# A change to a kernel

A Trainium2 kernel in Tile for eight cores. Each change is traced through the code before it is run; then its result is given, and at the end why.

## The inputs

From the reference program:

~~~python
kernel_name = 'mk_macaron_d2_jaxref_r8_62f761'
~~~

The reference program's inputs, by name, type and shape, before any split over the cores:

~~~text
L0_attn_x: bfloat16 [4, 512, 128]
L0_attn_qkv_w: bfloat16 [3072, 128]
L0_attn_out_w: bfloat16 [128, 1024]
L0_attn_bias_p: bfloat16 [16, 1, 1]
L0_attn_bias_a: bfloat16 [16, 1, 1]
L0_attn_rope_freqs: bfloat16 [32]
L0_ffn_gate_w: bfloat16 [32, 128]
L0_ffn_gate_b: bfloat16 [32]
L0_ffn_w1: bfloat16 [32, 129, 512]
L0_ffn_w2: bfloat16 [32, 513, 128]
L1_attn_Wq: bfloat16 [128, 128]
L1_attn_Wk: bfloat16 [128, 128]
L1_attn_Wv: bfloat16 [128, 128]
L1_attn_Wo: bfloat16 [128, 128]
L1_ffn_w_gate: bfloat16 [352, 128]
L1_ffn_w_up: bfloat16 [352, 128]
L1_ffn_w_down: bfloat16 [128, 352]
~~~

## The kernel

This version passes the check below. Parts that the changes do not touch are left out, as marked.

~~~python
import numpy as np
import concourse.bass as bass
from concourse import mybir
BF = mybir.dt.bfloat16
F32 = mybir.dt.float32
FR = mybir.dt.float32r
F16 = mybir.dt.float16
I32 = mybir.dt.int32
A = mybir.AluOpType
AF = mybir.ActivationFunctionType
AX = mybir.AxisListType
G = [list(range(8))]
EPS = 1e-5
MAGIC = 1.5 * 2.0**22
RTIE = 1.0 + 2.0**-21
def input_shard_spec():
    e8 = ("core_a", "core_b", "hbm")
    return {
        "L0_attn_x": (("core_a", "core_b"), None, None),
        "L0_attn_out_w": (None, "hbm"),
        "L0_attn_bias_p": ("hbm", None, None),
        "L0_attn_bias_a": ("hbm", None, None),
# ... lines 23 to 28 left out
    }
def _consts():
    r8 = np.sqrt(np.float64(8.0))
    slopes = np.array([2.0 ** (-0.5 * (i + 1)) for i in range(16)])
# ... lines 33 to 49 left out
def kernel(tc, ins, outs):
    nc = tc.nc
    out = outs[0]
    V, S, T, P = nc.vector, nc.scalar, nc.tensor, nc.gpsimd
# ... lines 54 to 60 left out
    with contextlib.ExitStack() as es:
        cp = es.enter_context(tc.sbuf_pool(name="const", bufs=1))
        wp = es.enter_context(tc.sbuf_pool(name="work", bufs=1))
        ps_sc = es.enter_context(tc.psum_pool(name="ps_sc", bufs=2))
        ps_acc = es.enter_context(tc.psum_pool(name="ps_acc", bufs=1))
        ps_mm = es.enter_context(tc.psum_pool(name="ps_mm", bufs=1))
        def ct(shape, dt, name):
            return cp.tile(shape, dt, name=name)
        mmc = [0]
        def mm_tile(name="mm", dt=F32, slot=None):
            if slot is None:
                slot = mmc[0] % 2
                mmc[0] += 1
            return ps_mm.tile([128, 512 if dt == F32 else 1024], dt, name=name, tag="mm%d" % slot)
        def act_tables(set_id, ap):
            S.add_instruction(
                mybir.InstLoadActFuncSet(
                    act_func_set_id=set_id, name=nc.get_next_instruction_name(),
                    ins=[S.lower_ap(ap)], outs=[S.lower_ap(ap)],
                )
            )
        xb = ct([128, 4, 128], BF, "xb")
        nc.sync.dma_start(out=xb[:], in_=ins["L0_attn_x"][0].rearrange("(t p) d -> p t d", p=128))
        cst = ct([128, 260], F32, "cst")
        S.dma_start(out=cst[:], in_=cst_d.ap())
        ident = cst[:, 0:128]
        gwb = ct([32, 128], BF, "gwb")
        nc.sync.dma_start(out=gwb[:], in_=ins["L0_ffn_gate_w"][:, :])
        w1 = ins["L0_ffn_w1"]
        w2 = ins["L0_ffn_w2"]
        w1sb = ct([128, 4, 512], BF, "w1sb")
        nc.sync.dma_start(out=w1sb[:], in_=w1[:, 0:128, :].rearrange("e d j -> d e j"))
        b1sb = ct([1, 4, 512], BF, "b1sb")
# ... lines 94 to 99 left out
        wqkv = ct([128, 3, 4, 128], BF, "wqkv")
# ... lines 101 to 105 left out
        owb = ct([128, 4, 128], BF, "owb")
        nc.sync.dma_start(out=owb[:], in_=ins["L0_attn_out_w"][:, :].rearrange("d (t f) -> d t f", f=128))
        pa = ct([128, 2, 8], BF, "pa")
# ... lines 109 to 111 left out
        frb = ct([128, 1], BF, "frb")
# ... lines 113 to 115 left out
        P.dma_start(out=augq[:], in_=aug_d.ap()[bass.ds(half, 1)].rearrange("a p c -> (a p) c"))
# ... lines 117 to 132 left out
        identb = ct([128, 128], BF, "identb")
        P.tensor_copy(identb[:], ident)
        epsc = ct([128, 1], F32, "epsc")
        V.memset(epsc[:], EPS)
        onesz = ct([1, 16], BF, "onesz")
        P.memset(onesz[:], 0.0)
        P.memset(onesz[:, 0:8], 1.0)
        ones8 = ct([1, 8], BF, "ones8")
        P.memset(ones8[:], 1.0)
        x32 = ct([128, 4, 128], F32, "x32")
        V.tensor_copy(x32[:], xb[:])
        def layernorm(x, nt, xn):
            st = wp.tile([128, nt, 6], F32, name="lnst", tag="lnst")
            mv = wp.tile([128, nt, 2], F32, name="lnmv", tag="lnmv")
            for t in range(nt):
                V.bn_stats(st[:, t, :], x[:, t, :])
            for t in range(nt):
                V.bn_aggr(mv[:, t, :], st[:, t, :])
            rs = wp.tile([128, nt], F32, name="lnrs", tag="lnrs")
            S.activation(rs[:], mv[:, :, 1], AF.Ln, bias=epsc[:, 0:1])
            S.activation(rs[:], rs[:], AF.Exp, scale=-0.5)
            for t in range(nt):
                V.tensor_scalar(xn[:, t, :], x[:, t, :], mv[:, t, 0:1], rs[:, t : t + 1], A.subtract, A.mult)
        def transpose_split(xn, nt, xh, xl):
            ps = mm_tile("xT")
            for t in range(nt):
                T.transpose(ps[:, t * 128 : t * 128 + 128], xn[:, t, :], ident)
            S.copy(xh, ps[:, 0 : nt * 128])
            V.tensor_tensor(xl, ps[:, 0 : nt * 128], xh, A.subtract)
        def quant(x, nb, np_, dst, floor, tag):
            big = tag == "w"
            am = wp.tile([np_, nb], F32, name="qam", tag=tag + "am")
            V.tensor_reduce(am[:], x, AX.X, A.max, apply_absolute_value=True)
            sc = wp.tile([np_, nb], F32, name="qsc", tag=tag + "sc")
            V.tensor_scalar(sc[:], am[:], 1.0 / 6.0, floor, A.mult, A.max)
            rs = wp.tile([np_, nb], F32, name="qrs", tag=tag + "rs")
            V.tensor_scalar(rs[:], sc[:], RTIE, None, A.mult)
            V.reciprocal(rs[:], rs[:])
            xn = wp.tile([np_, nb, 16], F32, name="qxn", tag="qr0" if big else tag + "xn", bufs=2 if big else 1)
            V.tensor_tensor(xn[:], x, rs[:].unsqueeze(2).to_broadcast([np_, nb, 16]), A.mult)
            c = wp.tile([np_, nb, 16], F32, name="qc", tag="qr1" if big else tag + "c", bufs=2 if big else 1)
# ... lines 174 to 178 left out
        gwT = ct([128, 32], BF, "gwT")
        def prep_gate():
            ps = mm_tile("gwps", BF)
            T.transpose(ps[:, 0:32], gwb[:], identb[0:32, 0:32])
            V.tensor_copy(gwT[:], ps[:, 0:32])
        def moe(xn, xh, xl, idx):
            lg = mm_tile("lg")
            T.matmul(lg[0:32, :], gwT[:], xh, start=True, stop=False)
            T.matmul(lg[0:32, :], gwT[:], xl, start=False, stop=True)
            v8 = wp.tile([32, 8], F32, name="v8", tag="v8")
            V.max(v8[:], lg[0:32, :])
            nm = wp.tile([32, 1], F32, name="nm", tag="nm")
            V.tensor_scalar(nm[:], v8[:, 0:1], -1.0, None, A.mult)
            ex = wp.tile([32, 512], F32, name="ex", tag="ex")
            sm = wp.tile([32, 1], F32, name="sm", tag="sm")
            S.activation(ex[:], lg[0:32, :], AF.Exp, bias=nm[:, 0:1], accum_out=sm[:])
            mk = wp.tile([32, 512], F32, name="mk", tag="mk")
            V.tensor_scalar(mk[:], lg[0:32, :], v8[:, 7:8], None, A.is_ge)
            rs = wp.tile([32, 1], F32, name="mrs", tag="mrs")
            V.reciprocal(rs[:], sm[:])
            M = wp.tile([32, 512], F32, name="M", tag="M")
            V.scalar_tensor_tensor(M[:], ex[:], rs[:, 0:1], mk[:], A.mult, A.mult)
            mt = mm_tile("mt")
            for t in range(4):
                T.transpose(mt[:, t * 32 : t * 32 + 32], M[:, t * 128 : t * 128 + 128], ident[0:32, 0:32])
            MT = wp.tile([128, 4, 32], F32, name="MT", tag="MT")
            V.tensor_copy(MT[:].rearrange("p t e -> p (t e)"), mt[:, 0:128])
            mg = mm_tile("mg")
            for t in range(4):
                T.matmul(mg[:, 0:32], xn[:, t, :], MT[:, t, :], start=(t == 0), stop=(t == 3))
            ms = wp.tile([128, 8, 4], F32, name="ms", tag="ms")
            V.tensor_copy(ms[:].rearrange("p a b -> p (a b)"), mg[:, 0:32])
            mr = wp.tile([128, 8, 4], F32, name="mr", tag="mr")
            with tc.collective(replica_groups=G, shared_outs=[mr[:]], sems=1) as cc:
                inc = cc.remote_dma_broadcast_einops(mr[:], ms[:], remote_sem=cc.sems[0], rearrange="R P S F -> S P R F")
                cc.wait_inc(cc.sems[0], inc, acquire=[mr[:]])
            mhl = wp.tile([128, 4, 2, 8], F16, name="mhl", tag="mhl")
            mre = mr[:].rearrange("p r e -> p e r")
            V.tensor_copy(mhl[:, :, 0, :], mre)
            V.tensor_tensor(mhl[:, :, 1, :], mre, mhl[:, :, 0, :], A.subtract)
            hp = mm_tile("hp")
            for ec in range(16):
                T.matmul(
                    hp[:, ec * 16 : ec * 16 + 16], b1sb[:, ec // 4, (ec % 4) * 128 : (ec % 4) * 128 + 128], onesz[:],
                    start=(ec == 0), stop=False, skip_group_check=True,
                )
            for ec in range(16):
                e, c = ec // 4, ec % 4
                T.matmul(
                    hp[:, ec * 16 : ec * 16 + 16], w1sb[:, e, c * 128 : c * 128 + 128],
                    mhl[:, e].rearrange("p a b -> p (a b)"), start=False, stop=(ec == 15), skip_group_check=True,
                )
            hs = wp.tile([128, 16, 8], F32, name="hs", tag="hs")
            V.tensor_reduce(hs[:], hp[:, 0:256].rearrange("p (a l r) -> p a r l", l=2, r=8), AX.X, A.add)
            hg = wp.tile([128, 16, 8], F32, name="hg", tag="hg")
            S.activation(hg[:], hs[:], AF.Gelu)
            act_tables(6, hg[0:1, 0, 0:1])
            hh = wp.tile([128, 2, 16, 8], F16, name="hh", tag="hh")
            V.tensor_copy(hh[:, 0], hg[:])
            V.tensor_tensor(hh[:, 1], hg[:], hh[:, 0], A.subtract)
            op = mm_tile("op")
            T.matmul(op[0:8, :], ones8[:], b2sb[:].rearrange("o e d -> o (e d)"), start=True, stop=False, skip_group_check=True)
            for e in range(4):
                for c in range(4):
                    for l in range(2):
                        T.matmul(
                            op[0:8, e * 128 : e * 128 + 128], hh[:, l, e * 4 + c, :], w2sb[:, e, c, :],
                            start=False, stop=(e == 3 and c == 3 and l == 1), skip_group_check=True,
                        )
            osb = wp.tile([8, 512], F32, name="osb", tag="osb")
            V.tensor_copy(osb[:], op[0:8, :])
            oall = wp.tile([32, 128], F32, name="oall", tag="oall")
            with tc.collective(replica_groups=G, shared_outs=[oall[:]], sems=1) as cc:
# ... lines 252 to 254 left out
                cc.wait_inc(cc.sems[0], inc, acquire=[oall[:]])
            return M, oall
        pos = ct([128, 512], F32, "pos")
        P.iota(pos[:], [[1, 512]], base=0, channel_multiplier=0, allow_small_or_imprecise_dtypes=True)
        frq = ct([128, 1], F32, "frq")
        V.tensor_copy(frq[:], frb[:])
        ang = wp.tile([128, 512], F32, name="ang", tag="ta", bufs=2)
        V.tensor_scalar(ang[:], pos[:], frq[:, 0:1], None, A.mult)
        nn = wp.tile([128, 512], F32, name="nn", tag="tb", bufs=2)
        V.tensor_scalar(nn[:], ang[:], float(1 / (2 * np.pi)), 1.5 * 2.0**23, A.mult, A.add)
        V.tensor_scalar(nn[:], nn[:], 1.5 * 2.0**23, None, A.subtract)
        C1 = 6.28125
        C2 = float(2 * np.pi - C1)
        V.scalar_tensor_tensor(ang[:], nn[:], -C1, ang[:], A.mult, A.add)
        V.scalar_tensor_tensor(ang[:], nn[:], -C2, ang[:], A.mult, A.add)
        V.tensor_scalar(nn[:], ang[:], float(np.pi / 2), float(-2 * np.pi), A.is_gt, A.mult)
        V.scalar_tensor_tensor(nn[:], ang[:], float(np.pi / 2), nn[:], A.add, A.add)
        PI = 3.1415925
        V.tensor_scalar(ang[:], ang[:], PI, -PI, A.min, A.max)
        V.tensor_scalar(nn[:], nn[:], PI, -PI, A.min, A.max)
        cosT = ct([128, 512], F32, "cosT")
        sinT = ct([128, 512], F32, "sinT")
        S.activation(cosT[:], nn[:], AF.Sin)
        S.activation(sinT[:], ang[:], AF.Sin)
        V.tensor_scalar(sinT[:], sinT[:], cst[:, 256:257], None, A.mult)
        act_tables(6, sinT[0:1, 0:1])
        prep_gate()
        xn = ct([128, 4, 128], F32, "xn")
        xh = ct([128, 512], F16, "xh")
        xl = ct([128, 512], F16, "xl")
        layernorm(x32, 4, xn)
        transpose_split(xn, 4, xh[:], xl[:])
        M, oall = moe(xn, xh[:], xl[:], 0)
        yp = mm_tile("yp")
        for t in range(4):
            T.matmul(yp[:, t * 128 : t * 128 + 128], M[:, t * 128 : t * 128 + 128], oall[:], start=True, stop=True)
        xf = x32[:].rearrange("p t d -> p (t d)")
        V.scalar_tensor_tensor(xf, yp[:], 0.5, xf, A.mult, A.add)
        wT = ct([128, 3, 512], BF, "wT")
        wR = ct([128, 2, 512], BF, "wR")
        for j in range(3):
            ps = mm_tile("wtp", BF)
            for t in range(4):
                T.transpose(ps[:, t * 128 : t * 128 + 128], wqkv[:, j, t, :], identb[:])
            S.copy(wT[:, j, :], ps[:, 0:512])
            if j < 2:
                src = ps[:, 0:512].rearrange("p (h two f) -> p h two f", two=2, f=32)
                dst = wR[:, j, :].rearrange("p (h two f) -> p h two f", two=2, f=32)
                S.copy(dst[:, :, 0, :], src[:, :, 1, :])
                S.copy(dst[:, :, 1, :], src[:, :, 0, :])
        owT = ct([128, 4, 128], F32, "owT")
        ps = mm_tile("owp", BF)
        for t in range(4):
            T.transpose(ps[:, t * 128 : t * 128 + 128], owb[:, t, :], identb[:])
        S.copy(owT[:].rearrange("p t d -> p (t d)"), ps[:, 0:512])
        pac = ct([128, 2, 8], F32, "pac")
        V.tensor_scalar(pac[:], pa[:], 0.01, None, A.max)
        V.tensor_scalar(pac[:, 0, :], pac[:, 0, :], -8.0, None, A.mult)
        dist = wp.tile([128, 896], F32, name="dist", tag="ee", bufs=3)
        P.iota(dist[:], [[1, 896]], base=-384, channel_multiplier=-1, allow_small_or_imprecise_dtypes=True)
        S.activation(dist[:], dist[:], AF.Abs)
        Lt = wp.tile([128, 8, 896], F32, name="Lt", tag="lt")
        for h in range(8):
            S.activation(Lt[:, h, :], dist[:], AF.Ln, scale=pac[:, 1, h : h + 1], bias=1.0)
            V.tensor_scalar(Lt[:, h, :], Lt[:, h, :], pac[:, 0, h : h + 1], None, A.mult)
        Et = wp.tile([128, 8, 512], F32, name="Et", tag="every")
        for h in range(0, 8, 2):
            S.activation(Et[:, h : h + 2, :], Lt[:, h : h + 2, 256:768], AF.Exp, scale=0.125)
        VH = ct([128, 4, 8, 128], FR, "VH")
        onesf = ct([128, 128], F32, "onesf")
        P.memset(onesf[:], 1.0)
        for t in range(4):
            P.tensor_copy(VH[:, t, :, 64:128], onesf[:, 0:64].unsqueeze(1).to_broadcast([128, 8, 64]))
        gs = ct([128, 2], F32, "gs")
        for j in range(2):
            gp = mm_tile("gram")
            for t in range(4):
                w_ = wT[:, j, t * 128 : t * 128 + 128]
                T.matmul(gp[:, t * 128 : t * 128 + 128], w_, w_, start=True, stop=True)
            gj = wp.tile([128, 512], F32, name="gj", tag="ta", bufs=2)
            S.activation(gj[:], gp[:], AF.Square, accum_out=gs[:, j : j + 1])
        gp = mm_tile("gram")
        T.matmul(gp[:, 0:2], onesf[:], gs[:], start=True, stop=True)
        g2 = ct([128, 2], F32, "g2")
        V.tensor_copy(g2[:], gp[:, 0:2])
        uns = ct([128, 1], F32, "uns")
        V.tensor_scalar(uns[:], g2[:, 0:1], g2[:, 1:2], float(30.0**4 / 2.0**16), A.mult, A.is_ge)
        unsi = ct([128, 1], I32, "unsi")
        V.tensor_copy(unsi[:], uns[:])
        safe8 = ct([128, 1], F32, "safe8")
        V.tensor_scalar(safe8[:], uns[:], -0.125, 0.125, A.mult, A.add)
        layernorm(x32, 4, xn)
        transpose_split(xn, 4, xh[:], xl[:])
        VL = wp.tile([128, 4, 8, 64], FR, name="VL", tag="vl8")
        for t in range(4):
            vp = mm_tile("vp")
            T.matmul(vp[:], xh[:, t * 128 : t * 128 + 128], wT[:, 2, :], start=True, stop=False)
            T.matmul(vp[:], xl[:, t * 128 : t * 128 + 128], wT[:, 2, :], start=False, stop=True)
            vv = vp[:].rearrange("p (h f) -> p h f", f=64)
            S.copy(VH[:, t, :, 0:64], vv)
            V.tensor_tensor(VL[:, t], vv, VH[:, t, :, 0:64].bitcast(F32), A.subtract)
        oT = wp.tile([128, 4, 512], F32, name="oT", tag="big8")
        def project(pr):
            rot = []
            for j in range(2):
                tt = []
                for w_, tab in ((wT, cosT), (wR, sinT)):
                    p_ = mm_tile("qa", slot=0)
                    T.matmul(p_[:], w_[:, j, pr * 128 : pr * 128 + 128], xh[:], start=True, stop=True)
                    t_ = wp.tile([128, 512], F32, name="ta", tag="ta", bufs=2)
                    V.tensor_tensor(t_[:], p_[:], tab[:], A.mult)
                    tt.append(t_)
                qr = wp.tile([128, 512], FR, name="qr%d" % j, tag="qr%d" % j, bufs=2)
                P.tensor_tensor(qr[:], tt[0][:], tt[1][:], A.add)
                rot.append(qr)
            return rot
        def attn0(true_max):
            yp = mm_tile("yo", slot=1)
            rot = project(0)
            for pr in range(4):
                q_, k_ = rot
                if true_max:
                    mrow = wp.tile([1, 2, 512], F32, name="mrow", tag="rc")
                    mcol = wp.tile([128, 2, 4], F32, name="mcol", tag="mcol")
                    for i in range(2):
                        for t in range(4):
                            sc = ps_sc.tile([128, 2, 512], F32, name="scm", tag="sc")
                            T.matmul(
                                sc[:, 0, :], q_[64 * i : 64 * i + 64, t * 128 : t * 128 + 128], k_[64 * i : 64 * i + 64, :],
                                start=True, stop=True, tile_position=(64 * i, 0),
                            )
                            zz = wp.tile([128, 2, 512], F32, name="zm", tag="ee", bufs=3)
                            V.tensor_tensor(zz[:, 0, :], sc[:, 0, :], Lt[:, 2 * pr + i, 384 - 128 * t : 896 - 128 * t], A.add)
                            V.tensor_reduce(mcol[:, i, t : t + 1], zz[:, 0, :], AX.X, A.max, negate=True)
                            mp = mm_tile("mp", slot=0)
                            T.transpose(mp[0:1, 0:128], mcol[:, i, t : t + 1], ident)
                            V.tensor_copy(mrow[:, i, t * 128 : t * 128 + 128], mp[0:1, 0:128])
                acc = ps_acc.tile([128, 2, 512], F32, name="acc", tag="acc")
                for kt in range(4):
                    sc = ps_sc.tile([128, 2, 512], F32, name="sc", tag="sc")
                    for i in range(2):
                        T.matmul(
                            sc[:, i, :], k_[64 * i : 64 * i + 64, kt * 128 : kt * 128 + 128], q_[64 * i : 64 * i + 64, :],
                            start=True, stop=not true_max, tile_position=(64 * i, 0), skip_group_check=true_max,
                        )
                        if true_max:
                            T.matmul(sc[:, i, :], onesf[0:1, :], mrow[:, i, :], start=False, stop=True, skip_group_check=True)
                    zz = wp.tile([128, 2, 512], F32, name="zz", tag="ee", bufs=3)
                    pt = wp.tile([128, 2, 512], FR, name="pt", tag="pt", bufs=3)
                    if kt == 1 and not true_max:
                        S.activation(zz[:], sc[:], AF.Exp, scale=safe8[:, 0:1])
                        P.tensor_tensor(pt[:], zz[:], Et[:, 2 * pr : 2 * pr + 2, :], A.mult)
                    else:
                        V.tensor_tensor(zz[:], sc[:], Lt[:, 2 * pr : 2 * pr + 2, 384 - 128 * kt : 896 - 128 * kt], A.add)
                        S.activation(pt[:], zz[:], AF.Exp, scale=0.125 if true_max else safe8[:, 0:1])
                    if kt == 1 and pr < 3:
                        rot = project(pr + 1)
                    for i in range(2):
                        h = 2 * pr + i
                        T.matmul(acc[:, i, :], VH[:, kt, h, :], pt[:, i, :], start=(kt == 0), stop=False, skip_group_check=True)
                        T.matmul(acc[0:64, i, :], VL[:, kt, h, :], pt[:, i, :], start=False, stop=(kt == 3), skip_group_check=True)
                rc = wp.tile([64, 2, 512], F32, name="rc", tag="rc")
                S.activation(rc[:], acc[64:128], AF.Ln)
                S.activation(rc[:], rc[:], AF.Exp, scale=-1.0)
                for i in range(2):
                    V.tensor_tensor(oT[64 * i : 64 * i + 64, pr, :], acc[0:64, i, :], rc[:, i, :], A.mult)
                for t in range(4):
                    T.matmul(
                        yp[:, t * 128 : t * 128 + 128], oT[:, pr, t * 128 : t * 128 + 128], owT[:, pr, :],
                        start=(pr == 0 and t == 0), stop=(pr == 3), skip_group_check=True,
                    )
            V.tensor_copy(ysb[:], yp[:])
        ysb = wp.tile([128, 512], F32, name="ysb", tag="ysb")
        attn0(False)
        flag = nc.values_load(unsi[0:1, 0:1], min_val=0, max_val=1)
        with tc.If(flag > 0):
            attn0(True)
        def add_full(every):
            V.tensor_tensor(xf, xf, every[:, bass.ds(bat * 2, 1), :].rearrange("p a f -> p (a f)"), A.add)
            V.tensor_tensor(xf, xf, every[:, bass.ds(bat * 2 + 1, 1), :].rearrange("p a f -> p (a f)"), A.add)
        def pair_sum(parts, dst_fn):
            every = wp.tile([128, 8, 512], F32, name="every", tag="every")
            with tc.collective(replica_groups=G, shared_outs=[every[:]], sems=1) as cc:
                inc = cc.remote_dma_broadcast_einops(every[:], parts, remote_sem=cc.sems[0], repeat="R p f -> S p R f")
                cc.wait_inc(cc.sems[0], inc, acquire=[every[:]])
            dst_fn(every)
        pair_sum(ysb[:], add_full)
# ... lines 442 to 454 left out
        for j in range(2):
            wf = wp.tile([88, 4, 128], F32, name="wf", tag="ta", bufs=2)
            P.tensor_copy(wf[:], wgu[:, j])
            wqz = wp.tile([88, 4, 128], F32, name="wqz", tag="tb", bufs=2)
# ... lines 459 to 468 left out
        KI = (128, 128, 96)
        ps = mm_tile("wdp")
# ... lines 471 to 475 left out
        def ffn():
            layernorm(xo, 2, xno)
            xq = wp.tile([128, 2, 128], F32, name="xq", tag="xq")
# ... lines 479 to 482 left out
            xqT = wp.tile([128, 256], F32, name="xqTs", tag="xqTs")
            S.copy(xqT[:], xp[:, 0:256])
            yp = ps_acc.tile([128, 2, 512], F32, name="ffy", tag="acc")[:, 0, :]
            for t in range(2):
                gu = ps_sc.tile([128, 2, 512], F32, name="gu", tag="sc")
                for j in range(2):
                    T.matmul(gu[:, j, 0:352], xqT[:, t * 128 : t * 128 + 128], wguT[:, j, :], start=True, stop=True)
                th = wp.tile([128, 352], F32, name="th", tag="th")
                S.activation(th[:], gu[:, 0, 0:352], AF.Tanh, scale=0.5)
                h = wp.tile([128, 352], F32, name="h", tag="h")
                V.scalar_tensor_tensor(h[:], th[:], 1.0, gu[:, 0, 0:352], A.add, A.mult)
                V.tensor_tensor(h[:], h[:], gu[:, 1, 0:352], A.mult)
                hq = wp.tile([128, 352], F32, name="hq", tag="hq")
# ... lines 496 to 499 left out
                hqT = wp.tile([128, 3, 128], F32, name="hqTs", tag="hqTs")
# ... lines 501 to 518 left out
        l1b = wp.tile([128, 7168], F32, name="l1b", tag="lt")
# ... lines 520 to 532 left out
        xall = wp.tile([128, 8, 512], F16, name="xall", tag="every")
# ... lines 534 to 551 left out
        zsb = wp.tile([128, 512], F32, name="zsb", tag="ysb")
        yT = wp.tile([128, 2, 512], F32, name="yT", tag="vl8")
        qk1 = wp.tile([128, 2, 2, 512], F32, name="qk1", tag="big8")
# ... lines 555 to 560 left out
        for g in range(2):
            aa = ps_acc.tile([128, 2, 512], F32, name="aa", tag="acc")
            ao, as_ = aa[:, 0, :], aa[:, 1, :]
            for kt in range(4):
                q0 = kt * 128
                for hp_ in range(2):
                    sc = ps_sc.tile([128, 2, 512], F32, name="sc1", tag="sc")
# ... lines 568 to 577 left out
                    p1 = wp.tile([128, 2, 512], F32, name="p1", tag="ee", bufs=3)
# ... lines 579 to 589 left out
            rc = wp.tile([128, 512], F32, name="rc1", tag="rc")
# ... lines 591 to 596 left out
        V.tensor_copy(zsb[:], zp[:])
        def add_own(every):
            ev = every[:].rearrange("p r (t d) -> p (r t) d", d=128)
            for a in range(2):
                V.tensor_tensor(xo[:], xo[:], ev[:, bass.ds(bat * 8 + 4 * a + half * 2, 2), :], A.add)
# ... lines 602 to 605 left out
        oall_ = wp.tile([128, 8, 256], BF, name="oall_", tag="every")
# ... lines 607 to 616 left out
~~~

## The check

Each version is built for the chip and then run in the instruction-level simulator with its race detector on. The run must end, and the outputs must be finite and agree with the reference within bounds. A version can fail by a data race, a semaphore race, a deadlock, NaN or inf, wrong values, a read of memory that it has not written, or a refusal by the build. The simulator fills memory that was never written with NaN and refuses most reads of bytes that still belong to an earlier tile. Tile gives a tile its slot at its first write; tiles of one tag take their slots in the order in which the code first writes them, while other ready work may be reordered; a deadlock over slots is found when the kernel is built. The race detector takes semaphore waits and drains, with what follows from them, as order. Queue order serves between TensorE's matmuls and transposes, except in the row-tile case below; on another engine it does not order a compute instruction's write after an earlier compute instruction's read, whatever the distance. It also counts as data races, when nothing orders them, two engines on one PSUM bank and 32-partition quadrant, reads included; two matmuls from different row tiles of one tiling mode into one bank and quadrant; and two Pool instructions in which different Q7 cores both read or both write the same 16 partitions, the cores being counted from each operand's start partition. A wait on an engine's compute instruction covers its earlier compute instructions. Most reads of SBUF or PSUM bytes last written under another tensor's name are refused, padding included.

## Change 1, to the kernel above

~~~diff
--- before.py
+++ after.py
@@ -79,6 +79,13 @@
                     ins=[S.lower_ap(ap)], outs=[S.lower_ap(ap)],
                 )
             )
+        ET = mybir.EngineType
+        es.enter_context(tc.manual_schedule(engines={ET.PE, ET.Activation, ET.DVE, ET.Pool}))
+        fillers = []
+        def F(n=1):
+            for _ in range(n):
+                if fillers:
+                    fillers.pop(0)()
         xb = ct([128, 4, 128], BF, "xb")
         nc.sync.dma_start(out=xb[:], in_=ins["L0_attn_x"][0].rearrange("(t p) d -> p t d", p=128))
         cst = ct([128, 260], F32, "cst")
@@ -139,6 +146,96 @@
         P.memset(onesz[:, 0:8], 1.0)
         ones8 = ct([1, 8], BF, "ones8")
         P.memset(ones8[:], 1.0)
+        hg6 = ct([1, 1], F32, "hg6")
+        V.memset(hg6[:], 0.0)
+        act_tables(6, hg6[:])
+        onesf = ct([128, 128], F32, "onesf")
+        V.memset(onesf[:], 1.0)
+        pos = ct([128, 512], F32, "pos")
+        P.iota(pos[:], [[1, 512]], base=0, channel_multiplier=0, allow_small_or_imprecise_dtypes=True)
+        dist = wp.tile([128, 896], F32, name="dist", tag="ee", bufs=3)
+        P.iota(dist[:], [[1, 896]], base=-384, channel_multiplier=-1, allow_small_or_imprecise_dtypes=True)
+        pac = ct([128, 2, 8], F32, "pac")
+        frq = ct([128, 1], F32, "frq")
+        cosT = ct([128, 512], F32, "cosT")
+        sinT = ct([128, 512], F32, "sinT")
+        Lt = wp.tile([128, 8, 896], F32, name="Lt", tag="lt")
+        Et = wp.tile([128, 8, 512], F32, name="Et", tag="every")
+        VH = ct([128, 4, 8, 128], FR, "VH")
+        wT = ct([128, 3, 512], BF, "wT")
+        wR = ct([128, 2, 512], BF, "wR")
+        owT = ct([128, 4, 128], F32, "owT")
+        ang = wp.tile([128, 512], F32, name="ang", tag="ta", bufs=2)
+        nn = wp.tile([128, 512], F32, name="nn", tag="tb", bufs=2)
+        RB = 1.5 * 2.0**23
+        C1 = 6.28125
+        C2 = float(2 * np.pi - C1)
+        PI = 3.1415925
+        ropes = [
+            lambda: V.tensor_copy(frq[:], frb[:]),
+            lambda: V.tensor_scalar(ang[:], pos[:], frq[:, 0:1], None, A.mult),
+            lambda: V.tensor_scalar(nn[:], ang[:], float(1 / (2 * np.pi)), RB, A.mult, A.add),
+            lambda: V.tensor_scalar(nn[:], nn[:], RB, None, A.subtract),
+            lambda: V.scalar_tensor_tensor(ang[:], nn[:], -C1, ang[:], A.mult, A.add),
+            lambda: V.scalar_tensor_tensor(ang[:], nn[:], -C2, ang[:], A.mult, A.add),
+            lambda: V.tensor_scalar(nn[:], ang[:], float(np.pi / 2), float(-2 * np.pi), A.is_gt, A.mult),
+            lambda: V.scalar_tensor_tensor(nn[:], ang[:], float(np.pi / 2), nn[:], A.add, A.add),
+            lambda: V.tensor_scalar(ang[:], ang[:], PI, -PI, A.min, A.max),
+            lambda: V.tensor_scalar(nn[:], nn[:], PI, -PI, A.min, A.max),
+        ]
+        def R(n):
+            for _ in range(n):
+                if ropes:
+                    ropes.pop(0)()
+        def sines():
+            act_tables(9, hg6[:])
+            S.activation(cosT[:], nn[:], AF.Sin)
+            S.activation(sinT[:], ang[:], AF.Sin)
+            P.tensor_scalar(sinT[:], sinT[:], cst[:, 256:257], None, A.mult)
+            act_tables(10, hg6[:])
+        def bias_tables(h0, h1):
+            for h in range(h0, h1):
+                S.activation(Lt[:, h, :], dist[:], AF.Ln, scale=pac[:, 1, h : h + 1], bias=1.0)
+                P.tensor_scalar(Lt[:, h, :], Lt[:, h, :], pac[:, 0, h : h + 1], None, A.mult)
+        def bias_factors():
+            for h in range(0, 8, 2):
+                S.activation(Et[:, h : h + 2, :], Lt[:, h : h + 2, 256:768], AF.Exp, scale=0.125)
+        def w_transposes(j):
+            ps = ps_sc.tile([128, 2048], BF, name="wtp", tag="sc")
+            for t in range(4):
+                T.transpose(ps[:, t * 128 : t * 128 + 128], wqkv[:, j, t, :] if j < 3 else owb[:, t, :], identb[:])
+            if j == 3:
+                V.tensor_copy(owT[:].rearrange("p t d -> p (t d)"), ps[:, 0:512])
+                return
+            V.tensor_copy(wT[:, j, :], ps[:, 0:512])
+            if j < 2:
+                src = wT[:, j, :].rearrange("p (h two f) -> p h two f", two=2, f=32)
+                dst = wR[:, j, :].rearrange("p (h two f) -> p h two f", two=2, f=32)
+                P.tensor_copy(dst[:, :, 0, :], src[:, :, 1, :])
+                P.tensor_copy(dst[:, :, 1, :], src[:, :, 0, :])
+        gs = ct([128, 2], F32, "gs")
+        g2 = ct([128, 2], F32, "g2")
+        uns = ct([128, 1], F32, "uns")
+        unsi = ct([128, 1], I32, "unsi")
+        safe8 = ct([128, 1], F32, "safe8")
+        def gram(j):
+            gp = ps_sc.tile([128, 2, 512], F32, name="gram", tag="sc")[:, 0, :]
+            for t in range(4):
+                w_ = wT[:, j, t * 128 : t * 128 + 128]
+                T.matmul(gp[:, t * 128 : t * 128 + 128], w_, w_, start=True, stop=True)
+            gj = wp.tile([128, 512], F32, name="gj", tag="pt", bufs=3)
+            S.activation(gj[:], gp, AF.Square, accum_out=gs[:, j : j + 1])
+        def gram_flag():
+            gp = ps_sc.tile([128, 2, 512], F32, name="gram", tag="sc")[:, 0, :]
+            T.matmul(gp[:, 0:2], onesf[:], gs[:], start=True, stop=True)
+            V.tensor_copy(g2[:], gp[:, 0:2])
+            V.tensor_scalar(uns[:], g2[:, 0:1], g2[:, 1:2], float(30.0**4 / 2.0**16), A.mult, A.is_ge)
+            V.tensor_copy(unsi[:], uns[:])
+            V.tensor_scalar(safe8[:], uns[:], -0.125, 0.125, A.mult, A.add)
+        V.tensor_scalar(pac[:], pa[:], 0.01, None, A.max)
+        V.tensor_scalar(pac[:, 0, :], pac[:, 0, :], -8.0, None, A.mult)
+        S.activation(dist[:], dist[:], AF.Abs)
+        bias_tables(0, 1)
         x32 = ct([128, 4, 128], F32, "x32")
         V.tensor_copy(x32[:], xb[:])
         def layernorm(x, nt, xn):
@@ -185,6 +282,7 @@
             lg = mm_tile("lg")
             T.matmul(lg[0:32, :], gwT[:], xh, start=True, stop=False)
             T.matmul(lg[0:32, :], gwT[:], xl, start=False, stop=True)
+            F()
             v8 = wp.tile([32, 8], F32, name="v8", tag="v8")
             V.max(v8[:], lg[0:32, :])
             nm = wp.tile([32, 1], F32, name="nm", tag="nm")
@@ -194,6 +292,7 @@
             S.activation(ex[:], lg[0:32, :], AF.Exp, bias=nm[:, 0:1], accum_out=sm[:])
             mk = wp.tile([32, 512], F32, name="mk", tag="mk")
             V.tensor_scalar(mk[:], lg[0:32, :], v8[:, 7:8], None, A.is_ge)
+            F()
             rs = wp.tile([32, 1], F32, name="mrs", tag="mrs")
             V.reciprocal(rs[:], sm[:])
             M = wp.tile([32, 512], F32, name="M", tag="M")
@@ -203,25 +302,28 @@
                 T.transpose(mt[:, t * 32 : t * 32 + 32], M[:, t * 128 : t * 128 + 128], ident[0:32, 0:32])
             MT = wp.tile([128, 4, 32], F32, name="MT", tag="MT")
             V.tensor_copy(MT[:].rearrange("p t e -> p (t e)"), mt[:, 0:128])
+            F()
             mg = mm_tile("mg")
             for t in range(4):
                 T.matmul(mg[:, 0:32], xn[:, t, :], MT[:, t, :], start=(t == 0), stop=(t == 3))
+            F()
             ms = wp.tile([128, 8, 4], F32, name="ms", tag="ms")
             V.tensor_copy(ms[:].rearrange("p a b -> p (a b)"), mg[:, 0:32])
             mr = wp.tile([128, 8, 4], F32, name="mr", tag="mr")
             with tc.collective(replica_groups=G, shared_outs=[mr[:]], sems=1) as cc:
                 inc = cc.remote_dma_broadcast_einops(mr[:], ms[:], remote_sem=cc.sems[0], rearrange="R P S F -> S P R F")
+                F(2)
+                hp = mm_tile("hp")
+                for ec in range(16):
+                    T.matmul(
+                        hp[:, ec * 16 : ec * 16 + 16], b1sb[:, ec // 4, (ec % 4) * 128 : (ec % 4) * 128 + 128], onesz[:],
+                        start=(ec == 0), stop=False, skip_group_check=True,
+                    )
                 cc.wait_inc(cc.sems[0], inc, acquire=[mr[:]])
             mhl = wp.tile([128, 4, 2, 8], F16, name="mhl", tag="mhl")
             mre = mr[:].rearrange("p r e -> p e r")
             V.tensor_copy(mhl[:, :, 0, :], mre)
             V.tensor_tensor(mhl[:, :, 1, :], mre, mhl[:, :, 0, :], A.subtract)
-            hp = mm_tile("hp")
-            for ec in range(16):
-                T.matmul(
-                    hp[:, ec * 16 : ec * 16 + 16], b1sb[:, ec // 4, (ec % 4) * 128 : (ec % 4) * 128 + 128], onesz[:],
-                    start=(ec == 0), stop=False, skip_group_check=True,
-                )
             for ec in range(16):
                 e, c = ec // 4, ec % 4
                 T.matmul(
@@ -232,7 +334,7 @@
             V.tensor_reduce(hs[:], hp[:, 0:256].rearrange("p (a l r) -> p a r l", l=2, r=8), AX.X, A.add)
             hg = wp.tile([128, 16, 8], F32, name="hg", tag="hg")
             S.activation(hg[:], hs[:], AF.Gelu)
-            act_tables(6, hg[0:1, 0, 0:1])
+            act_tables(6, hg6[0:1, 0:1])
             hh = wp.tile([128, 2, 16, 8], F16, name="hh", tag="hh")
             V.tensor_copy(hh[:, 0], hg[:])
             V.tensor_tensor(hh[:, 1], hg[:], hh[:, 0], A.subtract)
@@ -245,6 +347,7 @@
                             op[0:8, e * 128 : e * 128 + 128], hh[:, l, e * 4 + c, :], w2sb[:, e, c, :],
                             start=False, stop=(e == 3 and c == 3 and l == 1), skip_group_check=True,
                         )
+            F()
             osb = wp.tile([8, 512], F32, name="osb", tag="osb")
             V.tensor_copy(osb[:], op[0:8, :])
             oall = wp.tile([32, 128], F32, name="oall", tag="oall")
@@ -252,97 +355,35 @@
                 inc = cc.remote_dma_broadcast_einops(
                     oall[:], osb[:], remote_sem=cc.sems[0], rearrange="R S (e d) -> S (R e) d", sizes={"e": 4}
                 )
+                F()
                 cc.wait_inc(cc.sems[0], inc, acquire=[oall[:]])
             return M, oall
-        pos = ct([128, 512], F32, "pos")
-        P.iota(pos[:], [[1, 512]], base=0, channel_multiplier=0, allow_small_or_imprecise_dtypes=True)
-        frq = ct([128, 1], F32, "frq")
-        V.tensor_copy(frq[:], frb[:])
-        ang = wp.tile([128, 512], F32, name="ang", tag="ta", bufs=2)
-        V.tensor_scalar(ang[:], pos[:], frq[:, 0:1], None, A.mult)
-        nn = wp.tile([128, 512], F32, name="nn", tag="tb", bufs=2)
-        V.tensor_scalar(nn[:], ang[:], float(1 / (2 * np.pi)), 1.5 * 2.0**23, A.mult, A.add)
-        V.tensor_scalar(nn[:], nn[:], 1.5 * 2.0**23, None, A.subtract)
-        C1 = 6.28125
-        C2 = float(2 * np.pi - C1)
-        V.scalar_tensor_tensor(ang[:], nn[:], -C1, ang[:], A.mult, A.add)
-        V.scalar_tensor_tensor(ang[:], nn[:], -C2, ang[:], A.mult, A.add)
-        V.tensor_scalar(nn[:], ang[:], float(np.pi / 2), float(-2 * np.pi), A.is_gt, A.mult)
-        V.scalar_tensor_tensor(nn[:], ang[:], float(np.pi / 2), nn[:], A.add, A.add)
-        PI = 3.1415925
-        V.tensor_scalar(ang[:], ang[:], PI, -PI, A.min, A.max)
-        V.tensor_scalar(nn[:], nn[:], PI, -PI, A.min, A.max)
-        cosT = ct([128, 512], F32, "cosT")
-        sinT = ct([128, 512], F32, "sinT")
-        S.activation(cosT[:], nn[:], AF.Sin)
-        S.activation(sinT[:], ang[:], AF.Sin)
-        V.tensor_scalar(sinT[:], sinT[:], cst[:, 256:257], None, A.mult)
-        act_tables(6, sinT[0:1, 0:1])
         prep_gate()
         xn = ct([128, 4, 128], F32, "xn")
         xh = ct([128, 512], F16, "xh")
         xl = ct([128, 512], F16, "xl")
         layernorm(x32, 4, xn)
+        bias_tables(1, 2)
+        R(1)
         transpose_split(xn, 4, xh[:], xl[:])
+        for t in range(4):
+            P.tensor_copy(VH[:, t, :, 64:128], onesf[:, 0:64].unsqueeze(1).to_broadcast([128, 8, 64]))
+        fillers += [
+            lambda: (bias_tables(2, 3), R(1)),
+            lambda: (bias_tables(3, 4)),
+            lambda: (bias_tables(4, 6), R(3)),
+            lambda: (R(5)),
+            lambda: (bias_tables(6, 8), sines()),
+            lambda: (w_transposes(0), w_transposes(1)),
+            lambda: (gram(0), gram(1), w_transposes(2)),
+            lambda: (bias_factors(), gram_flag(), w_transposes(3)),
+        ]
         M, oall = moe(xn, xh[:], xl[:], 0)
         yp = mm_tile("yp")
         for t in range(4):
             T.matmul(yp[:, t * 128 : t * 128 + 128], M[:, t * 128 : t * 128 + 128], oall[:], start=True, stop=True)
         xf = x32[:].rearrange("p t d -> p (t d)")
         V.scalar_tensor_tensor(xf, yp[:], 0.5, xf, A.mult, A.add)
-        wT = ct([128, 3, 512], BF, "wT")
-        wR = ct([128, 2, 512], BF, "wR")
-        for j in range(3):
-            ps = mm_tile("wtp", BF)
-            for t in range(4):
-                T.transpose(ps[:, t * 128 : t * 128 + 128], wqkv[:, j, t, :], identb[:])
-            S.copy(wT[:, j, :], ps[:, 0:512])
-            if j < 2:
-                src = ps[:, 0:512].rearrange("p (h two f) -> p h two f", two=2, f=32)
-                dst = wR[:, j, :].rearrange("p (h two f) -> p h two f", two=2, f=32)
-                S.copy(dst[:, :, 0, :], src[:, :, 1, :])
-                S.copy(dst[:, :, 1, :], src[:, :, 0, :])
-        owT = ct([128, 4, 128], F32, "owT")
-        ps = mm_tile("owp", BF)
-        for t in range(4):
-            T.transpose(ps[:, t * 128 : t * 128 + 128], owb[:, t, :], identb[:])
-        S.copy(owT[:].rearrange("p t d -> p (t d)"), ps[:, 0:512])
-        pac = ct([128, 2, 8], F32, "pac")
-        V.tensor_scalar(pac[:], pa[:], 0.01, None, A.max)
-        V.tensor_scalar(pac[:, 0, :], pac[:, 0, :], -8.0, None, A.mult)
-        dist = wp.tile([128, 896], F32, name="dist", tag="ee", bufs=3)
-        P.iota(dist[:], [[1, 896]], base=-384, channel_multiplier=-1, allow_small_or_imprecise_dtypes=True)
-        S.activation(dist[:], dist[:], AF.Abs)
-        Lt = wp.tile([128, 8, 896], F32, name="Lt", tag="lt")
-        for h in range(8):
-            S.activation(Lt[:, h, :], dist[:], AF.Ln, scale=pac[:, 1, h : h + 1], bias=1.0)
-            V.tensor_scalar(Lt[:, h, :], Lt[:, h, :], pac[:, 0, h : h + 1], None, A.mult)
-        Et = wp.tile([128, 8, 512], F32, name="Et", tag="every")
-        for h in range(0, 8, 2):
-            S.activation(Et[:, h : h + 2, :], Lt[:, h : h + 2, 256:768], AF.Exp, scale=0.125)
-        VH = ct([128, 4, 8, 128], FR, "VH")
-        onesf = ct([128, 128], F32, "onesf")
-        P.memset(onesf[:], 1.0)
-        for t in range(4):
-            P.tensor_copy(VH[:, t, :, 64:128], onesf[:, 0:64].unsqueeze(1).to_broadcast([128, 8, 64]))
-        gs = ct([128, 2], F32, "gs")
-        for j in range(2):
-            gp = mm_tile("gram")
-            for t in range(4):
-                w_ = wT[:, j, t * 128 : t * 128 + 128]
-                T.matmul(gp[:, t * 128 : t * 128 + 128], w_, w_, start=True, stop=True)
-            gj = wp.tile([128, 512], F32, name="gj", tag="ta", bufs=2)
-            S.activation(gj[:], gp[:], AF.Square, accum_out=gs[:, j : j + 1])
-        gp = mm_tile("gram")
-        T.matmul(gp[:, 0:2], onesf[:], gs[:], start=True, stop=True)
-        g2 = ct([128, 2], F32, "g2")
-        V.tensor_copy(g2[:], gp[:, 0:2])
-        uns = ct([128, 1], F32, "uns")
-        V.tensor_scalar(uns[:], g2[:, 0:1], g2[:, 1:2], float(30.0**4 / 2.0**16), A.mult, A.is_ge)
-        unsi = ct([128, 1], I32, "unsi")
-        V.tensor_copy(unsi[:], uns[:])
-        safe8 = ct([128, 1], F32, "safe8")
-        V.tensor_scalar(safe8[:], uns[:], -0.125, 0.125, A.mult, A.add)
         layernorm(x32, 4, xn)
         transpose_split(xn, 4, xh[:], xl[:])
         VL = wp.tile([128, 4, 8, 64], FR, name="VL", tag="vl8")
@@ -354,26 +395,25 @@
             S.copy(VH[:, t, :, 0:64], vv)
             V.tensor_tensor(VL[:, t], vv, VH[:, t, :, 0:64].bitcast(F32), A.subtract)
         oT = wp.tile([128, 4, 512], F32, name="oT", tag="big8")
-        def project(pr):
-            rot = []
-            for j in range(2):
-                tt = []
-                for w_, tab in ((wT, cosT), (wR, sinT)):
-                    p_ = mm_tile("qa", slot=0)
-                    T.matmul(p_[:], w_[:, j, pr * 128 : pr * 128 + 128], xh[:], start=True, stop=True)
-                    t_ = wp.tile([128, 512], F32, name="ta", tag="ta", bufs=2)
-                    V.tensor_tensor(t_[:], p_[:], tab[:], A.mult)
-                    tt.append(t_)
-                qr = wp.tile([128, 512], FR, name="qr%d" % j, tag="qr%d" % j, bufs=2)
-                P.tensor_tensor(qr[:], tt[0][:], tt[1][:], A.add)
-                rot.append(qr)
-            return rot
+        def project(pr, j):
+            tt = []
+            for w_, tab in ((wT, cosT), (wR, sinT)):
+                p_ = mm_tile("qa", slot=0)
+                T.matmul(p_[:], w_[:, j, pr * 128 : pr * 128 + 128], xh[:], start=True, stop=True)
+                t_ = wp.tile([128, 512], F32, name="ta", tag="ta", bufs=2)
+                V.tensor_tensor(t_[:], p_[:], tab[:], A.mult)
+                tt.append(t_)
+            qr = wp.tile([128, 512], FR, name="qr%d" % j, tag="qr%d" % j, bufs=2)
+            P.tensor_tensor(qr[:], tt[0][:], tt[1][:], A.add)
+            return qr
         def attn0(true_max):
             yp = mm_tile("yo", slot=1)
-            rot = project(0)
-            for pr in range(4):
-                q_, k_ = rot
-                if true_max:
+            rots = {}
+            mrows = {}
+            scs = {}
+            def row_max(pr):
+                q_, k_ = rots[pr]
+                if True:
                     mrow = wp.tile([1, 2, 512], F32, name="mrow", tag="rc")
                     mcol = wp.tile([128, 2, 4], F32, name="mcol", tag="mcol")
                     for i in range(2):
@@ -389,40 +429,85 @@
                             mp = mm_tile("mp", slot=0)
                             T.transpose(mp[0:1, 0:128], mcol[:, i, t : t + 1], ident)
                             V.tensor_copy(mrow[:, i, t * 128 : t * 128 + 128], mp[0:1, 0:128])
-                acc = ps_acc.tile([128, 2, 512], F32, name="acc", tag="acc")
-                for kt in range(4):
-                    sc = ps_sc.tile([128, 2, 512], F32, name="sc", tag="sc")
-                    for i in range(2):
-                        T.matmul(
-                            sc[:, i, :], k_[64 * i : 64 * i + 64, kt * 128 : kt * 128 + 128], q_[64 * i : 64 * i + 64, :],
-                            start=True, stop=not true_max, tile_position=(64 * i, 0), skip_group_check=true_max,
-                        )
-                        if true_max:
-                            T.matmul(sc[:, i, :], onesf[0:1, :], mrow[:, i, :], start=False, stop=True, skip_group_check=True)
-                    zz = wp.tile([128, 2, 512], F32, name="zz", tag="ee", bufs=3)
-                    pt = wp.tile([128, 2, 512], FR, name="pt", tag="pt", bufs=3)
-                    if kt == 1 and not true_max:
-                        S.activation(zz[:], sc[:], AF.Exp, scale=safe8[:, 0:1])
-                        P.tensor_tensor(pt[:], zz[:], Et[:, 2 * pr : 2 * pr + 2, :], A.mult)
-                    else:
-                        V.tensor_tensor(zz[:], sc[:], Lt[:, 2 * pr : 2 * pr + 2, 384 - 128 * kt : 896 - 128 * kt], A.add)
-                        S.activation(pt[:], zz[:], AF.Exp, scale=0.125 if true_max else safe8[:, 0:1])
-                    if kt == 1 and pr < 3:
-                        rot = project(pr + 1)
-                    for i in range(2):
-                        h = 2 * pr + i
-                        T.matmul(acc[:, i, :], VH[:, kt, h, :], pt[:, i, :], start=(kt == 0), stop=False, skip_group_check=True)
-                        T.matmul(acc[0:64, i, :], VL[:, kt, h, :], pt[:, i, :], start=False, stop=(kt == 3), skip_group_check=True)
+                mrows[pr] = mrow
+            def scores(pr, kt):
+                if kt == 0 and true_max:
+                    row_max(pr)
+                q_, k_ = rots[pr]
+                sc = ps_sc.tile([128, 2, 512], F32, name="sc", tag="sc")
+                for i in range(2):
+                    T.matmul(
+                        sc[:, i, :], k_[64 * i : 64 * i + 64, kt * 128 : kt * 128 + 128], q_[64 * i : 64 * i + 64, :],
+                        start=True, stop=not true_max, tile_position=(64 * i, 0), skip_group_check=true_max,
+                    )
+                    if true_max:
+                        T.matmul(sc[:, i, :], onesf[0:1, :], mrows[pr][:, i, :], start=False, stop=True, skip_group_check=True)
+                scs[pr, kt] = sc
+            def probs(pr, kt):
+                sc = scs[pr, kt]
+                zz = wp.tile([128, 2, 512], F32, name="zz", tag="ee", bufs=3)
+                pt = wp.tile([128, 2, 512], FR, name="pt", tag="pt", bufs=3)
+                if kt == 1 and not true_max:
+                    S.activation(zz[:], sc[:], AF.Exp, scale=safe8[:, 0:1])
+                    P.tensor_tensor(pt[:], zz[:], Et[:, 2 * pr : 2 * pr + 2, :], A.mult)
+                else:
+                    V.tensor_tensor(zz[:], sc[:], Lt[:, 2 * pr : 2 * pr + 2, 384 - 128 * kt : 896 - 128 * kt], A.add)
+                    S.activation(pt[:], zz[:], AF.Exp, scale=0.125 if true_max else safe8[:, 0:1])
+                return pt
+            def values(pr, kt, pt, acc, first, last):
+                for i in range(2):
+                    h = 2 * pr + i
+                    T.matmul(acc[:, i, :], VH[:, kt, h, :], pt[:, i, :], start=first, stop=False, skip_group_check=True)
+                    T.matmul(acc[0:64, i, :], VL[:, kt, h, :], pt[:, i, :], start=False, stop=last, skip_group_check=True)
+            def normalize(pr, acc):
                 rc = wp.tile([64, 2, 512], F32, name="rc", tag="rc")
                 S.activation(rc[:], acc[64:128], AF.Ln)
                 S.activation(rc[:], rc[:], AF.Exp, scale=-1.0)
                 for i in range(2):
                     V.tensor_tensor(oT[64 * i : 64 * i + 64, pr, :], acc[0:64, i, :], rc[:, i, :], A.mult)
+            def out_proj(pr):
                 for t in range(4):
                     T.matmul(
                         yp[:, t * 128 : t * 128 + 128], oT[:, pr, t * 128 : t * 128 + 128], owT[:, pr, :],
                         start=(pr == 0 and t == 0), stop=(pr == 3), skip_group_check=True,
                     )
+            rots[0] = [project(0, 0), project(0, 1)]
+            if true_max:
+                units = [(pr, kt) for pr in range(4) for kt in range(4)]
+                for pr in range(4):
+                    acc = ps_acc.tile([128, 2, 512], F32, name="acc", tag="acc")
+                    for kt in range(4):
+                        scores(pr, kt)
+                        values(pr, kt, probs(pr, kt), acc, kt == 0, kt == 3)
+                    normalize(pr, acc)
+                    out_proj(pr)
+                    if pr < 3:
+                        rots[pr + 1] = [project(pr + 1, 0), project(pr + 1, 1)]
+            else:
+                units = [(pr, kt) for pr in range(4) for kt in (1, 0, 2, 3)]
+                scores(*units[0])
+                scores(*units[1])
+                pend = []
+                for u, (pr, kt) in enumerate(units):
+                    pt = probs(pr, kt)
+                    if u % 4 == 0:
+                        acc = ps_acc.tile([128, 2, 512], F32, name="acc", tag="acc")
+                        late = pt
+                    if u % 4 == 1 and pr > 0:
+                        normalize(pr - 1, pacc)
+                    if u % 4 < 2 and pr < 3:
+                        rots.setdefault(pr + 1, []).append(project(pr + 1, u % 4))
+                    if u + 2 < 16:
+                        scores(*units[u + 2])
+                    if u % 4 == 1 and pr > 0:
+                        out_proj(pr - 1)
+                    if u % 4 > 0:
+                        values(pr, kt, pt, acc, u % 4 == 1, False)
+                    if u % 4 == 3:
+                        values(pr, 1, late, acc, False, True)
+                        pacc = acc
+                normalize(3, pacc)
+                out_proj(3)
             V.tensor_copy(ysb[:], yp[:])
         ysb = wp.tile([128, 512], F32, name="ysb", tag="ysb")
         attn0(False)
~~~

### Trace

1. Hunks, in diff order.
 - Header: `tc.manual_schedule` over PE, Activation, DVE and Pool, so program order becomes queue order; list `fillers`, helper `F`.
 - Constants: new `hg6` [1,1]; `onesf`, `pos`, `dist`, `pac`, `Lt`, `Et`, `VH`, `wT`, `wR`, `owT`, `ang`, `nn`, `gs` move up. Closures `ropes`, `sines`, `bias_tables`, `w_transposes`, `gram`. PSUM for the last two moves from `mm*` to tag `sc`; `gj` moves from `ta` to `pt`.
 - `moe`: `F` calls; the bias half of `hp` moves before `wait_inc`; table load on `hg6`.
 - Old table block removed; eight fillers queued.
 - `attn0`: split into helpers; the False path is pipelined two score tiles ahead, kt order (1, 0, 2, 3).

2. Does every filler run before its result is read? `F` calls in `moe`: after `lg` (1), after `mk` (2), after `MT` (3), after `mg` (4), `F(2)` in the first collective (5, 6), after `op` (7), in the second collective (8). That is eight for eight. Rope steps: `R(1)` after layernorm, then 1+3+5, giving 10 of 10. `R(5)` runs in filler 4, and `sines` in filler 5 reads `nn` and `ang` after it.

3. Who writes `Lt` and `Et`? Heads: (0,1), (1,2), (2,3), (3,4), (4,6), (6,8), all eight. `bias_factors` is filler 8, after head 7. `pac` is written from `pa` before `bias_tables(0, 1)`, and `dist` by `P.iota`, then Abs. `wT[:, 0]` and `wT[:, 1]` come in filler 6, and `gram(0)`, `gram(1)` in filler 7. `gram_flag` reads `gs` in filler 8; `onesf` has its `V.memset` at the top. `wR` now copies from `wT` rather than PSUM, with the same bf16 values. All first reads follow writes under the same name.

4. Are the moved operations legal on Pool? `P.tensor_scalar` on `Lt` and `sinT`, and `P.tensor_copy` on `wR`, have SBUF operands only; the Trainium skill's PSUM page bars GpSimd from PSUM, and the PSUM copies of `w_transposes` and `gram_flag` are on `V`. Each Pool operand starts at partition 0, so core k handles the same 16 partitions each time. No different-core pair arises.

5. Do the table loads match the functions? In program order: set 6, Ln/Exp; `act_tables(9)`, two Sin; `act_tables(10)`, then Gelu as the next Activation function; `act_tables(6, hg6...)`, then Square and Exp. With Activation in manual order the loads no longer need a data edge through `hg`. The set numbers 9 and 10 cannot be checked against the printed lines; the activation page names sets, not numbers.

6. Do the PSUM shapes fit? `[128, 2048]` BF is 4096 bytes, as `[128, 2, 512]` F32 is: two banks. `w_transposes` uses columns 0 to 511, unit step, even runs. `gram` writes four 128-column groups, each start and stop; clearing earlier bits does not clear data, and nothing accumulates across groups. Each `sc` tile is read by DVE or ACT before a third is written.

7. Does early `hp` collide? `mm` slots run gwps 0, xT 1, lg 0, mt 1, mg 0, hp 1. `MT` has read `mt` before `hp`. The fillers between use tag `sc`, so `mg` and `hp` keep their banks. The accumulation begins at ec=0 with `start` and continues after the wait, with no other group in that bank. Seven unslotted calls go away, flipping parity afterwards; consecutive tiles still alternate, and the printed explicit slots do not depend on parity. Uses in left-out lines cannot be traced.

8. Pipelined path, first trip. `scores` (0,1) and (0,0) fill both `sc` slots. u=0: `probs` reads sc0, `late` is its pt, `project(1, 0)`, then `scores(0, 2)` takes sc0's slot, whose readers are already in the queues. u=1: `project(1, 1)`, `scores(0, 3)`, `values(0, 0)` with start. u=2: `scores(1, 1)` needs both of `rots[1]`: appended at u=0 and u=1. u=3: `values(0,3)`, then `late` with stop.

9. `pt` has `bufs=3`, and at u=3 a fourth is written while `late` is held. Is that a deadlock? u=0 holds A, u=1 B, u=2 C. A's last reader is after u=3's values, so taking A would be a cycle. B's readers are `values` at u=1, already earlier in program order, and slots come from a free pool at the first write, so B is available. At u=4 the new late tile can use A, whose readers ended at u=3. Strict rotation would break here; a free pool does not.

10. Middle trip, u=5 (pr=1): `normalize(0, pacc)` reads the single `acc` slot. `acc` for pr 1 was declared at u=4 but is first written by `values` at u=5, after `normalize` and `out_proj(0)`. PE waits on DVE, which waits on ACT reading old `acc`; no reader waits on the new one. `qr` has two slots per tag: for pr=2, pr 0's score matmuls have all been issued by u=1. `ta` slots are released by Pool's add, which follows Pool's `pt` product; that needs ACT, which needs an earlier matmul.

11. Last trip: u=14 and 15 issue no scores; `values(3, 3)`, `late`, then `normalize(3)` and `out_proj(3)`. `yp` starts only at pr=0, t=0; later groups overwrite cleared bits, then accumulate in disjoint columns. It stays in slot 1 while `project` uses slot 0.

12. Row tiles: head i writes bank i in each `sc` slot. `scm` writes bank 0 with both i, but reuse of the slot waits for the DVE read of the earlier tile. In the True path `mrow` and `rc` share one slot; all four `scores` read `mrow` before `normalize` writes `rc`, and the next `row_max` follows it. `acc` is read by ACT on quadrants 2 and 3, and DVE reads 0 and 1 after `rc`.

13. Tags: `dist` holds one of three `ee` slots until head 7 and frees before `zz`; `ang` and `nn` free after the sines; `gj` frees before `pt`. `Et` leaves `every` before `pair_sum`. Net SBUF growth is `hg6`, which is tiny.

14. Weighing: no printed line gives a certain fault. The riskiest access is the fourth live-range `pt` write at u=3, closed by `values(pr, kt, pt, acc, u % 4 == 1, False)` at u=1, which frees B. Residual risk lies in a slot cycle, or in left-out later code now run in program order. A pass is expected.

Verdict before the run: it passes the check (chance of passing: 72 in 100).

### Result

The version passed the check.

## Why change 1 passed

A near version deadlocked:

~~~text
concourse.bass_interp.DeadlockException: Deadlock detected!
Tile gram_414 (needed by I-415, InstMatmult from kernel.py::225) is waiting for a slot of tag 'mm0' of pool 'ps_mm' (bufs=1); all of that tag's slots are held by op_373.
If the tiles on a line above must be live at the same time, raise bufs= for their tag or give some of them another tag.
Core 0, ins I-416, InstMatmult from kernel.py::225 deadlocked waiting for instruction I-415, InstMatmult from kernel.py::225 to start in instruction I-416
Core 0, ins I-417, InstMatmult from kernel.py::225 deadlocked waiting for instruction I-415, InstMatmult from kernel.py::225 to start in instruction I-417
[cut]
~~~

From that version to this one:

~~~diff
--- before.py
+++ after.py
@@ -202,5 +202,5 @@
                 S.activation(Et[:, h : h + 2, :], Lt[:, h : h + 2, 256:768], AF.Exp, scale=0.125)
         def w_transposes(j):
-            ps = mm_tile("wtp", BF)
+            ps = ps_sc.tile([128, 2048], BF, name="wtp", tag="sc")
             for t in range(4):
                 T.transpose(ps[:, t * 128 : t * 128 + 128], wqkv[:, j, t, :] if j < 3 else owb[:, t, :], identb[:])
@@ -220,12 +220,12 @@
         safe8 = ct([128, 1], F32, "safe8")
         def gram(j):
-            gp = mm_tile("gram")
+            gp = ps_sc.tile([128, 2, 512], F32, name="gram", tag="sc")[:, 0, :]
             for t in range(4):
                 w_ = wT[:, j, t * 128 : t * 128 + 128]
                 T.matmul(gp[:, t * 128 : t * 128 + 128], w_, w_, start=True, stop=True)
             gj = wp.tile([128, 512], F32, name="gj", tag="pt", bufs=3)
-            S.activation(gj[:], gp[:], AF.Square, accum_out=gs[:, j : j + 1])
+            S.activation(gj[:], gp, AF.Square, accum_out=gs[:, j : j + 1])
         def gram_flag():
-            gp = mm_tile("gram")
+            gp = ps_sc.tile([128, 2, 512], F32, name="gram", tag="sc")[:, 0, :]
             T.matmul(gp[:, 0:2], onesf[:], gs[:], start=True, stop=True)
             V.tensor_copy(g2[:], gp[:, 0:2])
~~~

The riskiest place is the filler run by the `F()` between the `op` matmuls and `V.tensor_copy(osb[:], op[0:8, :])`. It issues `gram(0), gram(1), w_transposes(2)` while `op` is still unread.

In the near version these used `mm_tile`, which alternates two one-buffer tags. Recounted: gwps 0, xT 1, lg 0, mt 1, mg 0, the two wtp tiles 1 and 0, hp 1, op 0, gram(0) 1, gram(1) 0. The message agrees: gram_414 waits for 'mm0', held by op_373.

The closing edge is likely DVE's manual order, since the message does not print it. `V.tensor_copy(wT[:, j, :], ps[:, 0:512])` stands before the osb copy and needs transposes queued on PE behind the stuck gram. `op` is therefore never read.

Now `gp` and `ps` come from `ps_sc`, tag `sc`, with two slots. Their readers, `V.tensor_copy` or the Square, follow directly inside each closure, so no slot waits on a reader queued behind it. `op` keeps slot 0 until osb, and the next unslotted tile, `yp`, takes slot 1.

The rule, that a tile takes its slot at first write and a slot cycle is found at build, is the stated slot rule together with the message. The unchanged kernel had no filler between `op` and its reader.

On a chip. No chip run of this version is shown, and a pass in the simulator leaves that open.

The trace in hindsight. Step 7 decided it, with "The fillers between use tag `sc`", the very lines that separate this version from the deadlock. It stopped at `mg` and `hp`, though: it never followed `op` to slot 0, nor asked what filler 7 does before the osb copy. Step 14 then named the `pt` slots as the riskiest access; that analysis holds on recount (A, B, C, then B's slot), but it was not the place the near version broke.

Step 12's row-tile account skips the `onesf[0:1, :]` matmul into the same bank, which already stood in the passing kernel. 

Step 14's doubt about a slot cycle or left-out later code in program order is settled by the pass; the table numbers in step 5 rested on unseen facts.

To carry over. When filler work is put between a PSUM tile's last write and its reader under manual engine order, count the rotating slots to the filler's tiles. Check that no filler needs the slot of a tile whose reader is queued behind that filler.
